# A change to a kernel

A Trainium2 kernel in raw Bass. Each change is traced through the code before it is run; then its result is given, and at the end why.

## The inputs

From the reference program:

~~~python
kernel_name = 'mk_prb_d1_jaxref_r8_7a5701'
~~~

The reference program's inputs, by name, type and shape:

~~~text
L0_attn_x: float32 [16, 512, 128]
L0_attn_Wqkv: float32 [128, 384]
L0_attn_bqkv: float32 [384]
L0_attn_Wout: float32 [128, 128]
L0_attn_bout: float32 [128]
L0_ffn_router_w1: float32 [128, 128]
L0_ffn_router_w2: float32 [128, 16]
L0_ffn_w1: float32 [16, 128, 256]
L0_ffn_w2: float32 [16, 128, 256]
L0_ffn_w3: float32 [16, 256, 128]
~~~

## The kernel

This version passes the check below.

~~~python
from collections import namedtuple
from contextlib import ExitStack
import numpy as np
import concourse.bass as bass
from concourse import mybir
F32 = mybir.dt.float32
BF16 = mybir.dt.bfloat16
I32 = mybir.dt.int32
U32 = mybir.dt.uint32
ALU = mybir.AluOpType
ACT = mybir.ActivationFunctionType
AX_X = mybir.AxisListType.X
P = 128
HEADS = 16
HD = 8
CAP = 32
LN_EPS = 1e-5
W_EPS = 1e-9
DMA = 16
G = 4
KB = 4
Q_PARTS = (0, 1, 2, 0, 1, 0)
K_PARTS = (0, 0, 0, 1, 1, 2)
SCORE_ROWS = 96
STACK_ROWS = 98
TASK_AT = {0: "c0", 1: "q", 2: "k", 3: "v", 4: "c1", 5: "xe", 6: "gate0", 7: "value0", 8: "c2", 9: "o",
           10: "gate1", 11: "value1", 12: "c3", 13: "y"}
PROLOGUE = ["bias", "q", "k", "v", "c", "route"]
Batch = namedtuple("Batch", "n par first last")
def constants(S):
    theta = (10000.0 ** (-np.arange(0, HD, 2, dtype=np.float32) / HD)).astype(np.float32)
    freqs = np.arange(S, dtype=np.float32)[:, None] * theta[None, :]
    emb = np.concatenate([np.sin(freqs), np.cos(freqs)], axis=-1).astype(np.float32)
    table = np.zeros((P, S + P + 2), np.float32)
    table[:, :S] = np.repeat(emb.T, HEADS, axis=0)
    table[:, S:S + P] = np.eye(P, dtype=np.float32)
    for t in range(2):
        table[:, S + P + t] = S * (8 * t + np.arange(P) // 16)
    return table
def attention_and_experts(nc, x, Wqkv, bqkv, Wout, bout, rw1, rw2, w1, w2, w3, table, fill, out):
    B, S, D = x.shape
    E, _, FF = w1.shape
    T = S // P
    NF = FF // P
    assert (D, S, T, E, B, NF) == (P, 512, KB, 16, 16, 2)
    SCALE = float(HD) ** -0.5
    rows = x.rearrange("b s d -> (b s) d")
    out_rows = out.rearrange("b s d -> (b s) d")
    xn_rows = nc.dram_tensor("xn_rows", (B * S, D), F32).ap()
    xT_dram = nc.dram_tensor("xT_dram", (B * P, S), F32).ap()
    logits_dram = nc.dram_tensor("logits_dram", (B * E, S), F32).ap()
    split_dram = nc.dram_tensor("split_dram", (2, 2, 3, P, S), BF16).ap()
    o_dram = nc.dram_tensor("o_dram", (2, HEADS, HD + 1, S), F32).ap()
    rden_dram = nc.dram_tensor("rden_dram", (2, HEADS, S), F32).ap()
    with ExitStack() as ctx:
        def sb(name, shape, dt=F32):
            return ctx.enter_context(nc.sbuf_tensor(name, shape, dt))
        def sem(name):
            return ctx.enter_context(nc.semaphore(name))
        consts = sb("consts", [P, S + P + 2])
        emb = consts[:, 0:S]
        ident = consts[:, S:S + P]
        row_base = consts[:, S + P:S + P + 2]
        wqkv = sb("wqkv", [P, 3 * D])
        wqk = sb("wqk", [P, 2, D])
        wo = sb("wo", [P, D])
        rw1_sb = sb("rw1_sb", [P, P])
        rw2_sb = sb("rw2_sb", [P, E])
        bias_row = sb("bias_row", [1, 3 * D])
        bqk_row = sb("bqk_row", [1, 2, D])
        one = sb("one", [1, 1])
        bqk = sb("bqk", [P, 2])
        bv_all = sb("bv_all", [P, D])
        bout_all = sb("bout_all", [P, D])
        xb = sb("xb", [P, 2, T, D])
        xT = sb("xT", [P, 4, S])
        stats = sb("stats", [P, 2, T, 6])
        mean = sb("mean", [P, 2, T])
        apart = sb("apart", [P, 2, T])
        var_in = sb("var_in", [P, 2, T])
        pace = sb("pace", [P, 1])
        var_eps = sb("var_eps", [P, 2, T])
        minus_half = sb("minus_half", [P, T])
        rstd = sb("rstd", [P, 2, T])
        rt = sb("rt", [P, 2, S])
        rh = sb("rh", [P, 2, S])
        lg = sb("lg", [E, 2, S])
        router = sb("router", [P, 2, S])
        etop = sb("etop", [P, 2, CAP])
        rmax = sb("rmax", [P, 2])
        zsum = sb("zsum", [P, 2])
        tsum = sb("tsum", [P, 2])
        vals = sb("vals", [P, 2, CAP])
        idx = sb("idx", [P, 2, CAP], U32)
        route_in = sb("route_in", [P, 4, CAP])
        idx_all = sb("idx_all", [P, E * T], I32)
        w_all = sb("w_all", [P, E * T])
        idx_now = sb("idx_now", [P, 2, T], I32)
        q_stack = sb("q_stack", [P, 2, HEADS, S], BF16)
        k_stack = sb("k_stack", [P, 2, HEADS, S], BF16)
        full = sb("full", [P, 2, S])
        rest = sb("rest", [P, 2, S])
        split = sb("split", [P, 2, 3, S], BF16)
        v_ones = sb("v_ones", [P, 2, KB, HEADS, 32])
        mx = sb("mx", [P, 2, 16])
        cmax = sb("cmax", [16, 2, 2, P], BF16)
        probsT = sb("probsT", [P, 8, S])
        xt = probsT[:, 0:4, :].rearrange("p a (t d) -> p a t d", t=T)
        xn = probsT[:, 4:8, :].rearrange("p a (t d) -> p a t d", t=T)
        oT = sb("oT", [P, 2, S])
        num = sb("num", [P, S])
        den = sb("den", [P, S // 8])
        rden = sb("rden", [P, S // 8])
        rden_all = sb("rden_all", [P, S])
        onorm = sb("onorm", [P, S])
        att = sb("att", [P, T, D])
        w12 = sb("w12", [P, 2, 2, FF])
        w3_sb = sb("w3_sb", [P, 2, NF, D])
        xg = sb("xg", [P, 2, T, D])
        xe = sb("xe", [P, S])
        th = sb("th", [P, S])
        gated = sb("gated", [P, S])
        hT = sb("hT", [P, NF, S])
        ys = sb("ys", [P, T, D])
        psum = ctx.enter_context(nc.psum_tensor("psum", [P, 8, 512], F32))
        SM, ST, PV, MISC = (0, 1, 2), (3, 4, 5), 6, 7
        misc = psum[:, MISC, :]
        consts_in = sem("consts_in")
        weights_in = sem("weights_in")
        wo_in = sem("wo_in")
        ones_set = sem("ones_set")
        v_ones_set = sem("v_ones_set")
        half_set = sem("half_set")
        paced = sem("paced")
        fill_in = [sem("fill_in0"), sem("fill_in1")]
        wqk_made = sem("wqk_made")
        x_in = [sem(f"x_in{n}") for n in range(4)]
        ln_step = sem("ln_step")
        var_made = sem("var_made")
        rstd_made = sem("rstd_made")
        xn_made = sem("xn_made")
        xb_made = sem("xb_made")
        xT_done = sem("xT_done")
        xT_kept = sem("xT_kept")
        xT_made = sem("xT_made")
        hid_done = sem("hid_done")
        rt_made = sem("rt_made")
        rh_made = sem("rh_made")
        lg_done = sem("lg_done")
        lg_made = sem("lg_made")
        xn_out = [sem(f"xn_out{n}") for n in range(4)]
        xT_out = [sem(f"xT_out{n}") for n in range(4)]
        lg_out = [sem("lg_out0"), sem("lg_out1")]
        xb_out = [sem("xb_out0"), sem("xb_out1")]
        lg_in = [sem("lg_in0"), sem("lg_in1")]
        route_step = sem("route_step")
        exp_made = sem("exp_made")
        idx_copied = sem("idx_copied")
        xT_in = [sem("xT_in0"), sem("xT_in1")]
        w_in = [sem("w_in0"), sem("w_in1")]
        high_done = sem("high_done")
        middle_done = sem("middle_done")
        sub_done = sem("sub_done")
        split_out = sem("split_out")
        stacks_in = sem("stacks_in")
        sm_done = sem("sm_done")
        max_done = sem("max_done")
        chi_made = sem("chi_made")
        cmax_in = sem("cmax_in")
        st_done = sem("st_done")
        exp_done = sem("exp_done")
        pv_done = sem("pv_done")
        oT_made = sem("oT_made")
        oT_out = [sem("oT_out0"), sem("oT_out1")]
        num_in = sem("num_in")
        den_in = sem("den_in")
        rden_made = sem("rden_made")
        rden_out = sem("rden_out")
        rden_in = sem("rden_in")
        norm_made = sem("norm_made")
        misc_done = sem("misc_done")
        misc_free = sem("misc_free")
        th_made = sem("th_made")
        gathered = [sem("gathered0"), sem("gathered1")]
        added = sem("added")
        def after(eng, semaphore, count):
            if not (isinstance(count, int) and count <= 0):
                eng.wait_ge(semaphore, count)
        def through(b, par, per=DMA):
            return (b - par) * (per // 2) + per
        def before(b, par, per=DMA):
            return (b - par) * (per // 2)
        def ring(g, i, j):
            k = 16 * g + 4 * i + j
            return (k % 3 if k < 62 else (0, 2)[k - 62]), {62: 2, 63: 4, 0: 2, 1: 4}.get(k, 3)
        def among_first(b, number):
            return isinstance(b, int) and b < number
        def is_row(b, number):
            return isinstance(b, int) and b == number
        def after_all(eng, semaphores, count):
            for semaphore in semaphores:
                eng.wait_ge(semaphore, count)
        def tasks(bt):
            names = list(TASK_AT.values())
            if bt.first:
                names.remove("o")
            if bt.last:
                names = [n for n in names if n not in ("q", "k", "v", "c3")]
            return names
        def task_no(bt, name):
            if bt is None:
                return PROLOGUE.index(name)
            start = len(PROLOGUE) if bt.first else len(PROLOGUE) + len(TASK_AT) * bt.n - 1
            return start + tasks(bt).index(name)
        def batches(eng, body):
            body(Batch(0, 0, True, False))
            body(Batch(1, 1, False, False))
            with eng.Fori(1, B // 2 - 1) as i:
                body(Batch(2 * i, 0, False, False))
                body(Batch(2 * i + 1, 1, False, False))
            body(Batch(B - 2, 0, False, False))
            body(Batch(B - 1, 1, False, True))
        def phase1(body, b=None):
            for u in range(4):
                body(u if b is None else b + u, u % 2, u)
        def ahead(b, u):
            return b * (DMA // 4) + (DMA - u * (DMA // 4))
        block = ctx.enter_context(nc.Block())
        N_CONSTS, N_WEIGHTS = 4, 3
        @block.sync
        def _(sp):
            def load_x(b, u):
                after(sp, xn_made, b - 3)
                after(sp, xb_made, b - 3)
                sp.dma_start(xt[:, u], rows[bass.ds(b * S, S), :].rearrange("(t p) d -> p t d", p=P)
                             ).then_inc(x_in[u], DMA)
            def store_row(b, par, u):
                after(sp, xn_made, b + 1)
                sp.dma_start(xn_rows[bass.ds(b * S, S), :].rearrange("(t p) d -> p t d", p=P), xn[:, u]
                             ).then_inc(xn_out[u], DMA)
                after(sp, xb_made, b + 1)
                sp.dma_start(out_rows[bass.ds(b * S, S), :].rearrange("(t p) d -> p t d", p=P), xb[:, par]
                             ).then_inc(xb_out[par], DMA)
                after(sp, xT_made, b + 1)
                sp.dma_start(xT_dram[bass.ds(b * P, P), :], xT[:, u]).then_inc(xT_out[u], DMA)
            load_x(0, 0)
            sp.dma_start(consts[:], table).then_inc(consts_in, DMA)
            sp.dma_start(rw1_sb[:], rw1).then_inc(consts_in, DMA)
            sp.dma_start(rw2_sb[:], rw2).then_inc(consts_in, DMA)
            sp.dma_start(bout_all[:], bout.rearrange("(a d) -> a d", a=1).broadcast_to([P, D])).then_inc(consts_in, DMA)
            load_x(1, 1)
            sp.dma_start(wqkv[:], Wqkv).then_inc(weights_in, DMA)
            sp.dma_start(bias_row[:], bqkv.rearrange("(a d) -> a d", a=1)).then_inc(weights_in, DMA)
            sp.dma_start(bv_all[:], bqkv[2 * D:3 * D].rearrange("(a d) -> a d", a=1).broadcast_to([P, D])
                         ).then_inc(weights_in, DMA)
            load_x(2, 2)
            load_x(3, 3)
            sp.dma_start(wo[:], Wout.rearrange("(h d) n -> d h n", d=HD)).then_inc(wo_in, DMA)
            def store_parts(b, par):
                after(sp, stacks_in, 6 * DMA * (b - 1))
                after(sp, sub_done, 4 * b + 3)
                sp.dma_start(split_dram[par, 0].rearrange("q p s -> p q s"), split[:, 0]).then_inc(split_out, DMA)
                after(sp, sub_done, 4 * b + 4)
                sp.dma_start(split_dram[par, 1].rearrange("q p s -> p q s"), split[:, 1]).then_inc(split_out, DMA)
            def fill_stacks(b, par):
                after(sp, split_out, 2 * DMA * b + 2 * DMA)
                at = 0
                for part, n in enumerate((3, 2, 1)):
                    sp.dma_start(q_stack[at:at + 8 * n, par], split_dram[par, 0, 0:n].rearrange(
                        "q (d h) s -> (q d) h s", h=HEADS)).then_inc(stacks_in, DMA)
                    sp.dma_start(k_stack[at:at + 8 * n, par], split_dram[par, 1, part:part + 1].rearrange(
                        "q (d h) s -> q d h s", h=HEADS).broadcast_to([n, HD, HEADS, S])).then_inc(stacks_in, DMA)
                    at += 8 * n
            def first_rows(b, par, u):
                store_row(b, par, u)
                load_x(b + 4, u)
            def clear_unused_rows(par):
                unused = SCORE_ROWS - 8 * len(Q_PARTS)
                for stack in (q_stack, k_stack):
                    sp.dma_start(stack[SCORE_ROWS - unused:SCORE_ROWS, par].rearrange("p h s -> p (h s)"),
                                 fill[0:1, :].broadcast_to([unused, HEADS * S])).then_inc(fill_in[par], DMA)
                sp.dma_start(k_stack[SCORE_ROWS:STACK_ROWS, par].rearrange("p h s -> p (h s)"),
                             fill[1:2, :].broadcast_to([2, HEADS * S])).then_inc(fill_in[par], DMA)
            clear_unused_rows(0)
            with sp.Fori(0, 2) as i:
                phase1(first_rows, 4 * i)
            store_parts(0, 0)
            phase1(first_rows, 8)
            def load_logits(t):
                after_all(sp, lg_out, DMA * (t + 1) * B // 4)
                sp.dma_start(router[:, t], logits_dram.rearrange("(t p) s -> t p s", p=P)[t]).then_inc(lg_in[t], DMA)
            def last_rows(b, par, u):
                store_row(b, par, u)
                if u == 0:
                    load_logits(0)
                elif u == 1:
                    fill_stacks(0, 0)
            phase1(last_rows, B - 4)
            for n, w in enumerate((w1, w2)):
                sp.dma_start(w12[:, 0, n, :], w[0]).then_inc(w_in[0], DMA)
            sp.dma_start(w3_sb[:, 0], w3[0].rearrange("(f p) d -> p f d", p=P)).then_inc(w_in[0], DMA)
            clear_unused_rows(1)
            load_logits(1)
            def load_xT(b, par):
                after_all(sp, xT_out, DMA * B // 4)
                sp.dma_start(xT[:, par], xT_dram[bass.ds(b * P, P), :]).then_inc(xT_in[par], DMA)
            after(sp, hid_done, B)
            load_xT(1, 1)
            def move_cmax(v, par, gg, task):
                cp = gg % 2
                after(sp, misc_free, task + 1)
                after(sp, st_done, 16 * (v - 7))
                for r in range(2):
                    sp.dma_start(q_stack[SCORE_ROWS + r:SCORE_ROWS + r + 1, par, G * gg:G * gg + G, :].rearrange(
                        "r h (b q) -> r (h b) q", b=KB), cmax[:, cp, r, :]).then_inc(cmax_in, DMA)
            def store_oT(b, par, g):
                after(sp, oT_made, 4 * b + g + 1)
                for j in range(G):
                    sp.dma_start(o_dram[par, G * g + j], oT[32 * j:32 * j + HD + 1, g % 2, :]
                                 ).then_inc(oT_out[g % 2], DMA)
            def load_den(b, par):
                after_all(sp, oT_out, 2 * G * DMA * (b + 1))
                after(sp, rden_made, b)
                sp.dma_start(den[:], o_dram[par, :, HD].rearrange("h (c s) -> h c s", c=8)).then_inc(den_in, DMA)
                after(sp, norm_made, b)
                sp.dma_start(num[:], o_dram[par, :, 0:HD].rearrange("h d s -> d h s")).then_inc(num_in, DMA)
            def store_rden(b, par):
                after(sp, rden_made, b + 1)
                sp.dma_start(rden_dram[par].rearrange("h (c s) -> (h c) s", c=8), rden[:]).then_inc(rden_out, DMA)
            def spread_rden(b, par):
                after(sp, rden_out, DMA * (b + 1))
                sp.dma_start(rden_all[:], rden_dram[par:par + 1].broadcast_to([HD, HEADS, S])).then_inc(rden_in, DMA)
            move_cmax(0, 0, 0, task_no(None, "c"))
            def body(bt):
                b, par = bt.n, bt.par
                if not bt.last:
                    if not bt.first:
                        prev = task_no(Batch(b, par, False, False), "c0") - 1
                        after(sp, misc_done, prev + 1)
                    for n, w in enumerate((w1, w2)):
                        sp.dma_start(w12[:, 1 - par, n, :], w.rearrange("e p f -> (e p) f")[bass.ds((b + 1) * P, P), :]
                                     ).then_inc(w_in[1 - par], DMA)
                    sp.dma_start(w3_sb[:, 1 - par], w3.rearrange("e f d -> (e f) d")[bass.ds((b + 1) * FF, FF), :]
                                 .rearrange("(f p) d -> p f d", p=P)).then_inc(w_in[1 - par], DMA)
                move_cmax(4 * b + 1, par, 1, task_no(bt, "c0"))
                if not bt.first:
                    store_oT(b - 1, 1 - par, 3)
                    load_den(b - 1, 1 - par)
                if not bt.last:
                    store_parts(b + 1, 1 - par)
                if not bt.first:
                    store_rden(b - 1, 1 - par)
                move_cmax(4 * b + 2, par, 2, task_no(bt, "c1"))
                if not bt.last:
                    fill_stacks(b + 1, 1 - par)
                    if not is_row(b, B - 2):
                        after(sp, misc_done, task_no(bt, "c0"))
                        load_xT(b + 2, par)
                if not bt.first:
                    spread_rden(b - 1, 1 - par)
                store_oT(b, par, 0)
                move_cmax(4 * b + 3, par, 3, task_no(bt, "c2"))
                store_oT(b, par, 1)
                if not bt.last:
                    move_cmax(4 * b + 4, 1 - par, 0, task_no(bt, "c3"))
                store_oT(b, par, 2)
            batches(sp, body)
            store_oT(B - 1, 1, 3)
            load_den(B - 1, 1)
            store_rden(B - 1, 1)
            spread_rden(B - 1, 1)
        @block.tensor
        def _(pe):
            pe.wait_ge(consts_in, DMA * N_CONSTS)
            def logits(b, par):
                pe.wait_ge(rh_made, b + 1)
                after(pe, lg_made, b - 1)
                nc.tensor.matmul(psum[0:E, 4 + par, :], rw2_sb[:], rh[:, par], start=True, stop=True
                                 ).then_inc(lg_done, 1)
            def route_body(b, par, u):
                pe.wait_ge(xn_made, b + 1)
                after(pe, xT_made, b - 1)
                for t in range(T):
                    last = nc.tensor.transpose(psum[:, par, t * P:(t + 1) * P], xn[:, u, t, :], ident)
                last.then_inc(xT_done, 1)
                if not among_first(b, 2):
                    logits(b - 2, par)
                pe.wait_ge(xT_made, b + 1)
                after(pe, rh_made, b - 1)
                nc.tensor.matmul(psum[:, 2 + par, :], rw1_sb[:], xT[:, u], start=True, stop=True
                                 ).then_inc(hid_done, 1)
            def start_task(no):
                after(pe, misc_free, no)
            def xT_of(b, par):
                return xe[:] if is_row(b, 0) else xT[:, par]
            def project_qk(no, b, par, n):
                if n == 0 and not is_row(b, 0):
                    pe.wait_ge(xT_in[par], before(b, par) if par == 0 else through(b, par))
                start_task(no)
                nc.tensor.matmul(misc, wqk[:, n, :], xT_of(b, par), start=True, stop=True).then_inc(misc_done, 1)
            def project_v(no, b, par):
                start_task(no)
                for t in range(T):
                    last = nc.tensor.matmul(misc[:, t * P:(t + 1) * P], xT_of(b, par)[:, t * P:(t + 1) * P],
                                            wqkv[:, 2 * D:3 * D], start=True, stop=True)
                last.then_inc(misc_done, 1)
            def transpose_max(no, v, gp):
                pe.wait_ge(max_done, 16 * v + 16)
                start_task(no)
                nc.tensor.transpose(misc[0:16, 0:P], mx[:, gp, :], ident).then_inc(misc_done, 1)
            def score_for_max(b, par, g, i, j):
                n = 64 * b + 16 * g + 4 * i + j
                if (g, i, j) == (0, 0, 0):
                    pe.wait_ge(stacks_in, 6 * DMA * b + 6 * DMA)
                    if is_row(b, 1):
                        pe.wait_ge(fill_in[1], 3 * DMA)
                bank, ago = ring(g, i, j)
                after(pe, max_done, n - ago + 1)
                h = G * g + i
                nc.tensor.matmul(psum[:, SM[bank], :], q_stack[0:SCORE_ROWS, par, h, j * P:(j + 1) * P],
                                 k_stack[0:SCORE_ROWS, par, h, :], start=True, stop=True).then_inc(sm_done, 1)
            def score_for_exp(b, par, g, i, j):
                m = 64 * b + 16 * g + 4 * i + j
                if (i, j) == (0, 0):
                    pe.wait_ge(cmax_in, 2 * DMA * (4 * b + g) + 2 * DMA)
                bank, ago = ring(g, i, j)
                after(pe, exp_done, m - ago + 1)
                h = G * g + j
                nc.tensor.matmul(psum[:, ST[bank], :], k_stack[0:STACK_ROWS, par, h, i * P:(i + 1) * P],
                                 q_stack[0:STACK_ROWS, par, h, :], start=True, stop=True).then_inc(st_done, 1)
            def times_v(b, par, g, i, v_task):
                step = 16 * b + 4 * g + i
                pe.wait_ge(exp_done, 4 * step + 4)
                if (g, i) == (0, 0):
                    pe.wait_ge(misc_free, v_task + 1)
                if i == 0:
                    after(pe, oT_made, 4 * b + g)
                for j in range(G):
                    last = nc.tensor.matmul(psum[32 * j:32 * j + 32, PV, :], v_ones[:, par, i, G * g + j, :],
                                            probsT[:, 4 * (i % 2) + j, :], start=(i == 0), stop=(i == KB - 1))
                last.then_inc(pv_done, 1)
            def project_out(no, b):
                pe.wait_ge(norm_made, b + 1)
                start_task(no)
                for t in range(T):
                    last = nc.tensor.matmul(misc[:, t * P:(t + 1) * P], onorm[:, t * P:(t + 1) * P], wo[:],
                                            start=True, stop=True)
                last.then_inc(misc_done, 1)
            def first_rows(b, par, u):
                route_body(b, par, u)
                if b == 0:
                    pe.wait_ge(weights_in, DMA * N_WEIGHTS)
                    pe.wait_ge(wqk_made, 2)
                    for n in range(2):
                        last = nc.tensor.matmul(misc[:, n:n + 1], bqk_row[0:1, n, :], one[0:1, 0:1], start=True,
                                                stop=True)
                    last.then_inc(misc_done, 1)
                    pe.wait_ge(xT_kept, 1)
                elif b == 1:
                    project_qk(1, 0, 0, 0)
                elif b == 2:
                    project_qk(2, 0, 0, 1)
                elif b == 3:
                    project_v(3, 0, 0)
            phase1(first_rows)
            phase1(route_body, 4)
            with pe.Fori(2, B // 4) as i:
                phase1(route_body, 4 * i)
            logits(B - 2, 0)
            logits(B - 1, 1)
            pe.wait_ge(fill_in[0], 3 * DMA)
            for g in range(2):
                for i in range(4):
                    for j in range(4):
                        score_for_max(0, 0, g, i, j)
                if g == 0:
                    transpose_max(4, 0, 0)
            pe.wait_ge(route_step, ROUTE_STEPS)
            start_task(5)
            for n in range(4):
                last = nc.tensor.transpose(misc[0:CAP, n * P:(n + 1) * P], route_in[:, n, :], ident)
            last.then_inc(misc_done, 1)
            def body(bt):
                b, par = bt.n, bt.par
                for s in range(16):
                    g, i = divmod(s, 4)
                    for j in range(4):
                        if g < 2:
                            score_for_max(b, par, g + 2, i, j)
                        elif not bt.last:
                            score_for_max(b + 1, 1 - par, g - 2, i, j)
                        score_for_exp(b, par, g, i, j)
                        if j == 2 and s:
                            times_v(b, par, (s - 1) // 4, (s - 1) % 4,
                                    task_no(None, "v") if bt.first else v_task_of_prev(bt))
                        elif j == 2 and not bt.first:
                            times_v(b - 1, 1 - par, 3, 3, None)
                    name = TASK_AT.get(s)
                    if name not in tasks(bt):
                        continue
                    no = task_no(bt, name)
                    if name[0] == "c":
                        transpose_max(no, 4 * b + g + 1, (g + 1) % 2)
                    elif name in ("q", "k"):
                        project_qk(no, b + 1, 1 - par, "qk".index(name))
                    elif name == "v":
                        project_v(no, b + 1, 1 - par)
                    elif name == "o":
                        project_out(no, b - 1)
                    elif name == "xe":
                        pe.wait_ge(gathered[par], through(b, par, T * DMA))
                        start_task(no)
                        for t in range(T):
                            last = nc.tensor.transpose(misc[:, t * P:(t + 1) * P], xg[:, par, t, :], ident)
                        last.then_inc(misc_done, 1)
                    elif name[:-1] in ("gate", "value"):
                        n, f = (0 if name[0] == "g" else 1), int(name[-1])
                        if (n, f) == (0, 0):
                            pe.wait_ge(w_in[par], through(b, par, 3 * DMA))
                        start_task(no)
                        nc.tensor.matmul(misc, w12[:, par, n, f * P:(f + 1) * P], xe[:], start=True, stop=True
                                         ).then_inc(misc_done, 1)
                    elif name == "y":
                        start_task(no)
                        for t in range(T):
                            for f in range(NF):
                                last = nc.tensor.matmul(misc[:, t * P:(t + 1) * P], hT[:, f, t * P:(t + 1) * P],
                                                        w3_sb[:, par, f, :], start=(f == 0), stop=(f == NF - 1))
                        last.then_inc(misc_done, 1)
            pe.wait_ge(lg_made, B)
            pe.wait_ge(v_ones_set, 1)
            pe.wait_ge(wo_in, DMA)
            batches(pe, body)
            times_v(B - 1, 1, 3, 3, None)
            project_out(task_no(Batch(B - 1, 1, False, True), "y") + 1, B - 1)
        @block.scalar
        def _(act):
            def middle_part(b, n):
                act.wait_ge(sub_done, 4 * b + n + 1)
                nc.scalar.copy(split[:, n, 1, :], rest[:, n]).then_inc(middle_done, 1)
            def router_out(b, par):
                act.wait_ge(lg_done, b + 1)
                after(act, lg_out[par], before(b, par))
                nc.scalar.mul(lg[:, par], psum[0:E, 4 + par, :], 0.5).then_inc(lg_made, 1)
            def store_logits(b, par):
                act.wait_ge(lg_made, b + 1)
                act.dma_start(logits_dram[bass.ds(b * E, E), :], lg[:, par]).then_inc(lg_out[par], DMA)
            def route_body(b, par, u):
                if is_row(b, 5) or is_row(b, 6):
                    middle_part(0, b - 5)
                act.wait_ge(xT_done, b + 1)
                if is_row(b, 0):
                    nc.scalar.copy(xe[:], psum[:, par, :]).then_inc(xT_kept, 1)
                if not among_first(b, 4):
                    act.wait_ge(xT_out[u], ahead(b - 4, u))
                after(act, hid_done, b - 3)
                nc.scalar.copy(xT[:, u], psum[:, par, :]).then_inc(xT_made, 1)
                if not among_first(b, 3):
                    store_logits(b - 3, 1 - par)
                act.wait_ge(hid_done, b + 1)
                after(act, rh_made, b - 1)
                nc.scalar.activation(rt[:, par], psum[:, 2 + par, :], ACT.Tanh, scale=0.5).then_inc(rt_made, 1)
                if not among_first(b, 2):
                    router_out(b - 2, par)
            phase1(route_body)
            phase1(route_body, 4)
            with act.Fori(2, B // 4) as i:
                phase1(route_body, 4 * i)
            store_logits(B - 3, 1)
            router_out(B - 2, 0)
            store_logits(B - 2, 0)
            router_out(B - 1, 1)
            store_logits(B - 1, 1)
            def high_part(no, v, gp):
                act.wait_ge(misc_done, no + 1)
                after(act, cmax_in, 2 * DMA * (v - 1))
                nc.scalar.mul(cmax[:, gp, 0, :], misc[0:16, 0:P], -1.0).then_inc(chi_made, 1)
            def router_exp(t):
                act.wait_ge(route_step, TOP_STEPS * t + 2)
                nc.scalar.activation(full[:, t, :], router[:, t, :], ACT.Exp, bias=rmax[:, t:t + 1],
                                     accum_out=zsum[:, t:t + 1])
                act.wait_ge(route_step, TOP_STEPS * t + TOP_STEPS)
                nc.scalar.activation(etop[:, t, :], vals[:, t, :], ACT.Exp, bias=rmax[:, t:t + 1],
                                     accum_out=tsum[:, t:t + 1]).then_inc(exp_made, 1)
            router_exp(0)
            high_part(4, 0, 0)
            router_exp(1)
            def save_oT(b, g):
                act.wait_ge(pv_done, 16 * b + 4 * g + 4)
                after(act, oT_out[g % 2], G * DMA * (2 * b + g // 2))
                nc.scalar.copy(oT[:, g % 2], psum[:, PV, :]).then_inc(oT_made, 1)
            def body(bt):
                b, par = bt.n, bt.par
                for s in range(16):
                    g, i = divmod(s, 4)
                    for j in range(4):
                        m = 64 * b + 4 * s + j
                        act.wait_ge(st_done, m + 1)
                        if j == 0:
                            after(act, pv_done, 16 * b + s - 1)
                        nc.scalar.activation(probsT[:, 4 * (i % 2) + j, :], psum[:, ST[ring(g, i, j)[0]], :], ACT.Exp, scale=SCALE
                                             ).then_inc(exp_done, 1)
                        if j == 0:
                            task(bt, s - 1)
                        if (s, j) in ((3, 1), (4, 1)) and not bt.last:
                            middle_part(b + 1, s - 3)
                        if j == 2 and i == 0 and not (bt.first and g == 0):
                            save_oT(b if g else b - 1, (g - 1) % 4)
            def task(bt, s):
                b, g = bt.n, s // 4
                name = TASK_AT.get(s)
                if name not in tasks(bt):
                    return
                no = task_no(bt, name)
                if name[0] == "c":
                    high_part(no, 4 * b + g + 1, (g + 1) % 2)
                elif name == "xe":
                    act.wait_ge(misc_done, no + 1)
                    nc.scalar.copy(xe[:], misc).then_inc(misc_free, 1)
                elif name == "o":
                    act.wait_ge(misc_done, no + 1)
                    after(act, added, DMA * 5 * (b - 1))
                    nc.scalar.copy(att[:].rearrange("p t d -> p (t d)"), misc).then_inc(misc_free, 1)
                elif name[0] == "g":
                    act.wait_ge(misc_done, no + 1)
                    nc.scalar.activation(th[:], misc, ACT.Tanh, scale=0.5).then_inc(th_made, 1)
            after_all(act, xn_out, DMA * B // 4)
            batches(act, body)
            save_oT(B - 1, 3)
            no = task_no(Batch(B - 1, 1, False, True), "y") + 1
            act.wait_ge(misc_done, no + 1)
            act.wait_ge(added, DMA * 5 * (B - 1))
            nc.scalar.copy(att[:].rearrange("p t d -> p (t d)"), misc).then_inc(misc_free, 1)
        @block.vector
        def _(dve):
            nc.vector.memset(one[:], 1.0).then_inc(ones_set, 1)
            def hidden(b, par):
                dve.wait_ge(rt_made, b + 1)
                after(dve, lg_done, b - 1)
                nc.vector.scalar_tensor_tensor(rh[:, par], rt[:, par], 1.0, psum[:, 2 + par, :], ALU.add, ALU.mult
                                               ).then_inc(rh_made, 1)
            def statistics(b, par, u):
                dve.wait_ge(x_in[u], ahead(b, u))
                for t in range(T):
                    last = nc.vector.bn_stats(stats[:, par, t, :], xt[:, u, t, :])
                last.then_inc(ln_step, 1)
                dve.wait_ge(ln_step, 3 * b + 1)
                even, odd = stats[:, par, :, 0:3], stats[:, par, :, 3:6]
                nc.vector.tensor_tensor(mean[:, par], even[:, :, 1], odd[:, :, 1], ALU.add)
                nc.vector.tensor_tensor(apart[:, par], even[:, :, 1], odd[:, :, 1], ALU.subtract)
                nc.vector.tensor_tensor(var_eps[:, par], even[:, :, 2], odd[:, :, 2], ALU.add).then_inc(ln_step, 1)
                dve.wait_ge(ln_step, 3 * b + 2)
                nc.vector.tensor_scalar(mean[:, par], mean[:, par], 0.5, None, ALU.mult)
                nc.vector.scalar_tensor_tensor(apart[:, par], apart[:, par], 0.25, apart[:, par], ALU.mult, ALU.mult)
                nc.vector.tensor_scalar(var_in[:, par], var_eps[:, par], 1.0 / D, LN_EPS, ALU.mult, ALU.add
                                        ).then_inc(ln_step, 1)
                dve.wait_ge(ln_step, 3 * b + 3)
                nc.vector.tensor_tensor(var_eps[:, par], var_in[:, par], apart[:, par], ALU.add).then_inc(var_made, 1)
            def layer_norm(b, par, u):
                dve.wait_ge(rstd_made, b + 1)
                if not among_first(b, 4):
                    dve.wait_ge(xn_out[u], ahead(b - 4, u))
                after(dve, xT_done, b - 3)
                for t in range(T):
                    last = nc.vector.tensor_scalar(xn[:, u, t, :], xt[:, u, t, :], mean[:, par, t:t + 1],
                                                   rstd[:, par, t:t + 1], ALU.subtract, ALU.mult)
                last.then_inc(xn_made, 1)
            def fold_weights():
                dve.wait_ge(weights_in, DMA * N_WEIGHTS)
                for src, dst in ((wqkv, wqk), (bias_row, bqk_row)):
                    v = src[:, 0:2 * D].rearrange("p (n h d) -> p n h d", n=2, h=HEADS)
                    o = dst[:].rearrange("p n (d h) -> p n h d", d=HD)
                    for n in range(2):
                        nc.vector.tensor_tensor(o[:, n, :, 0:4], v[:, n, :, 0:4], v[:, n, :, 1::2], ALU.subtract)
                        last = nc.vector.tensor_tensor(o[:, n, :, 4:8], v[:, n, :, 4:8], v[:, n, :, 0::2], ALU.add)
                    last.then_inc(wqk_made, 1)
            def scale_and_rotate(no, b, n):
                dve.wait_ge(misc_done, no + 1)
                after(dve, sub_done, 4 * (b - 1) + n + 1)
                nc.vector.scalar_tensor_tensor(full[:, n], misc, bqk[:, n:n + 1], emb, ALU.add, ALU.mult
                                               ).then_inc(misc_free, 1)
                dve.wait_ge(misc_free, no + 1)
                after(dve, split_out, 2 * DMA * b)
                nc.vector.tensor_copy(split[:, n, 0, :], full[:, n]).then_inc(high_done, 1)
            def save_v(no, b, par):
                dve.wait_ge(misc_done, no + 1)
                after(dve, pv_done, 16 * (b - 1))
                nc.vector.tensor_tensor(
                    v_ones[:, par, :, :, 0:HD], misc.rearrange("p (k h d) -> p k h d", k=KB, h=HEADS),
                    bv_all[:].rearrange("p (a h d) -> p a h d", a=1, h=HEADS).broadcast_to([P, KB, HEADS, HD]),
                    ALU.add).then_inc(misc_free, 1)
            def maximum(b, g, i, j):
                n = 64 * b + 16 * g + 4 * i + j
                dve.wait_ge(sm_done, n + 1)
                nc.vector.tensor_reduce(mx[:, g % 2, 4 * i + j:4 * i + j + 1], psum[:, SM[ring(g, i, j)[0]], :], AX_X, ALU.max
                                        ).then_inc(max_done, 1)
            def low_part(no, v, gp):
                dve.wait_ge(chi_made, v + 1)
                nc.vector.scalar_tensor_tensor(cmax[:, gp, 1, :], misc[0:16, 0:P], -1.0, cmax[:, gp, 0, :],
                                               ALU.mult, ALU.subtract).then_inc(misc_free, 1)
            def invert_den(b):
                dve.wait_ge(den_in, DMA * (b + 1))
                after(dve, rden_out, DMA * b)
                nc.vector.reciprocal(rden[:], den[:]).then_inc(rden_made, 1)
            def normalise(b):
                dve.wait_ge(num_in, DMA * (b + 1))
                dve.wait_ge(rden_in, DMA * (b + 1))
                nc.vector.tensor_tensor(onorm[:], num[:], rden_all[:], ALU.mult).then_inc(norm_made, 1)
            def route_body(b, par, u):
                statistics(b, par, u)
                if not among_first(b, 3):
                    hidden(b - 3, 1 - par)
                if not is_row(b, 0):
                    layer_norm(b - 1, 1 - par, (u - 1) % 4)
                if is_row(b, 1):
                    fold_weights()
                if is_row(b, 2):
                    dve.wait_ge(misc_done, 1)
                    nc.vector.tensor_copy(bqk[:], misc[:, 0:2]).then_inc(misc_free, 1)
                elif is_row(b, 3):
                    dve.wait_ge(misc_free, 1)
                    scale_and_rotate(1, 0, 0)
                elif is_row(b, 4):
                    scale_and_rotate(2, 0, 1)
                elif is_row(b, 5):
                    save_v(3, 0, 0)
            phase1(route_body)
            phase1(route_body, 4)
            with dve.Fori(2, B // 4) as i:
                phase1(route_body, 4 * i)
            hidden(B - 3, 1)
            layer_norm(B - 1, 1, 3)
            steps = [0]
            def chain(ins):
                steps[0] += 1
                ins.then_inc(route_step, 1)
                dve.wait_ge(route_step, steps[0])
            def next_eight(t, r):
                if r == 0:
                    dve.wait_ge(lg_in[t], DMA)
                source = router if r == 0 else rest
                top = vals[:, t, 8 * r:8 * r + 8]
                chain(nc.vector.max(top, source[:, t, :]))
                if r == 0:
                    chain(nc.vector.tensor_scalar(rmax[:, t:t + 1], vals[:, t, 0:1], -1.0, None, ALU.mult))
                chain(nc.vector.max_index(idx[:, t, 8 * r:8 * r + 8], top, source[:, t, :]))
                if r < CAP // 8 - 1:
                    chain(nc.vector.match_replace(rest[:, t, :], top, source[:, t, :], -3.0e38))
            def weights(t):
                chain(nc.vector.tensor_scalar(route_in[:, t, :], idx[:, t, :], row_base[:, t:t + 1], None, ALU.add))
                dve.wait_ge(exp_made, t + 1)
                chain(nc.vector.scalar_tensor_tensor(tsum[:, t:t + 1], zsum[:, t:t + 1], W_EPS, tsum[:, t:t + 1],
                                                     ALU.mult, ALU.add))
                chain(nc.vector.reciprocal(tsum[:, t:t + 1], tsum[:, t:t + 1]))
                chain(nc.vector.tensor_scalar(route_in[:, 2 + t, :], etop[:, t, :], tsum[:, t:t + 1], None, ALU.mult))
            next_eight(0, 0)
            hidden(B - 2, 0)
            hidden(B - 1, 1)
            next_eight(0, 1)
            next_eight(0, 2)
            next_eight(0, 3)
            for g in range(2):
                for i in range(4):
                    for j in range(4):
                        maximum(0, g, i, j)
                if g == 0:
                    low_part(4, 0, 0)
            for r in range(CAP // 8):
                next_eight(1, r)
            assert steps[0] == 2 * TOP_STEPS
            weights(0)
            weights(1)
            assert steps[0] == ROUTE_STEPS
            dve.wait_ge(misc_done, 6)
            for bl in range(4):
                for n, dst in ((0, idx_all), (1, w_all)):
                    src = misc[0:CAP, 2 * n * P:2 * (n + 1) * P].rearrange("c (t r e) -> c e t r", t=4, r=4)[:, :, :, bl]
                    last = nc.vector.tensor_copy(dst[32 * bl:32 * bl + 32, :].rearrange("c (e t) -> c e t", e=E), src)
            last.then_inc(misc_free, 1)
            def body(bt):
                b, par = bt.n, bt.par
                for s in range(16):
                    g, i = divmod(s, 4)
                    for j in range(4):
                        if g < 2:
                            maximum(b, g + 2, i, j)
                        elif not bt.last:
                            maximum(b + 1, g - 2, i, j)
                        if j == 1:
                            task(bt, s - 1)
                        if j == 3 and s == 3 and not bt.first:
                            invert_den(b - 1)
                        if j == 3 and s == 8 and not bt.first:
                            after(dve, misc_done, task_no(bt, "c0"))
                            normalise(b - 1)
            def task(bt, s):
                b, par, g = bt.n, bt.par, s // 4
                name = TASK_AT.get(s)
                if name not in tasks(bt):
                    return
                no = task_no(bt, name)
                if name[0] == "c":
                    low_part(no, 4 * b + g + 1, (g + 1) % 2)
                elif name == "q":
                    scale_and_rotate(no, b + 1, 0)
                elif name == "k":
                    scale_and_rotate(no, b + 1, 1)
                elif name == "v":
                    save_v(no, b + 1, 1 - par)
                elif name[0] == "g":
                    dve.wait_ge(th_made, 2 * b + int(name[-1]) + 1)
                    nc.vector.scalar_tensor_tensor(gated[:], th[:], 1.0, misc, ALU.add, ALU.mult
                                                   ).then_inc(misc_free, 1)
                elif name[:-1] == "value":
                    dve.wait_ge(misc_done, no + 1)
                    nc.vector.scalar_tensor_tensor(hT[:, int(name[-1]), :], misc, 0.5, gated[:], ALU.mult,
                                                   ALU.mult).then_inc(misc_free, 1)
                elif name == "y":
                    dve.wait_ge(misc_done, no + 1)
                    after(dve, added, DMA * 5 * b)
                    nc.vector.tensor_tensor(
                        ys[:], misc.rearrange("p (t d) -> p t d", t=T),
                        w_all[:, bass.ds(b * T, T)].rearrange("p (t a) -> p t a", a=1).broadcast_to([P, T, D]),
                        ALU.mult).then_inc(misc_free, 1)
            batches(dve, body)
            invert_den(B - 1)
            normalise(B - 1)
        @block.gpsimd
        def _(pool):
            def pool_after(semaphore, count, nth):
                after(pool, semaphore, count)
                after(pool, paced, nth)
                nc.gpsimd.tensor_tensor(pace[:], minus_half[:, 0:1], minus_half[:, 0:1], ALU.add
                                        ).then_inc(paced, 1)
            nc.gpsimd.memset(minus_half[:], -0.5).then_inc(half_set, 1)
            pool.wait_ge(half_set, 1)
            def route_body(b, par, u):
                after(pool, var_made, b + 1)
                nc.gpsimd.tensor_tensor(rstd[:, par], var_eps[:, par], minus_half[:], ALU.pow).then_inc(rstd_made, 1)
                if is_row(b, 0):
                    pool.wait_ge(consts_in, DMA * N_CONSTS)
                for row, n, part in ((4, 0, 1), (5, 1, 1), (6, 0, 2), (7, 1, 2)):
                    if is_row(b, row):
                        subtract(0, n, part)
                after(pool, x_in[u], ahead(b, u))
                after(pool, xb_out[par], before(b, par))
                nc.gpsimd.tensor_tensor(xb[:, par], xt[:, u], bout_all[:].rearrange("p (a d) -> p a d", a=1)
                                        .broadcast_to([P, T, D]), ALU.add).then_inc(xb_made, 1)
            def subtract(b, n, part):
                after(pool, high_done if part == 1 else middle_done, 2 * b + n + 1)
                if part == 1:
                    nc.gpsimd.tensor_tensor(rest[:, n], full[:, n], split[:, n, 0, :], ALU.subtract
                                            ).then_inc(sub_done, 1)
                else:
                    nc.gpsimd.tensor_tensor(split[:, n, 2, :], rest[:, n], split[:, n, 1, :], ALU.subtract
                                            ).then_inc(sub_done, 1)
            def four_subtractions(b):
                for part in (1, 2):
                    for n in range(2):
                        subtract(b, n, part)
            def gather(b, par, nth):
                nc.gpsimd.tensor_copy(idx_now[:, par], idx_all[:, bass.ds(b * T, T)]).then_inc(idx_copied, 1)
                pool_after(idx_copied, b + 1, nth)
                for t in range(T):
                    nc.gpsimd.indirect_dma_start(xg[:, par, t, :], None, xn_rows, bass.IndirectOffsetOnAxis(
                        ap=idx_now[:, par, t:t + 1], axis=0)).then_inc(gathered[par], DMA)
            def add_expert(b, par, nth):
                for t in range(T):
                    nc.gpsimd.indirect_dma_start(out_rows, bass.IndirectOffsetOnAxis(
                        ap=idx_now[:, par, t:t + 1], axis=0), ys[:, t, :], None, compute_op=ALU.add
                    ).then_inc(added, DMA)
                    pool_after(added, DMA * 5 * b + DMA * (t + 1), nth + t)
            def add_attention(b, nth):
                pool.dma_start(out_rows[bass.ds(b * S, S), :].rearrange("(t p) d -> p t d", p=P), att[:],
                               accum_op=ALU.add).then_inc(added, DMA)
                pool_after(added, DMA * 5 * b + DMA * 5, nth)
            phase1(route_body)
            phase1(route_body, 4)
            with pool.Fori(2, B // 4) as i:
                phase1(route_body, 4 * i)
            for par in range(2):
                last = nc.gpsimd.memset(v_ones[:, par, :, :, HD:32], 1.0)
            last.then_inc(v_ones_set, 1)
            pool_after(misc_free, 6, 0)
            for par in range(2):
                pool.wait_ge(xn_out[par], DMA * B // 4)
                pool_after(xn_out[2 + par], DMA * B // 4, 2 * par + 1)
                pool_after(xb_out[par], DMA * B // 2, 2 * par + 2)
            gather(0, 0, 5)
            def body(bt):
                b, par = bt.n, bt.par
                nth = 7 + 9 * (b - 1)
                if not bt.last:
                    four_subtractions(b + 1)
                if bt.first:
                    gather(1, 1, 6)
                    return
                pool_after(misc_free, task_no(bt, "c0"), nth)
                add_expert(b - 1, 1 - par, nth + 1)
                pool_after(misc_free, task_no(bt, "o") + 1, nth + 5)
                add_attention(b - 1, nth + 6)
                if not bt.last:
                    pool_after(misc_done, task_no(bt, "c0"), nth + 7)
                    gather(b + 1, 1 - par, nth + 8)
            batches(pool, body)
            end = task_no(Batch(B - 1, 1, False, True), "y") + 1
            nth = 7 + 9 * (B - 1) - 2
            pool_after(misc_free, end, nth)
            add_expert(B - 1, 1, nth + 1)
            pool_after(misc_free, end + 1, nth + 5)
            add_attention(B - 1, nth + 6)
TOP_STEPS = 3 * (CAP // 8)
ROUTE_STEPS = 2 * (TOP_STEPS + 4)
def v_task_of_prev(bt):
    order = [n for n in TASK_AT.values()]
    if isinstance(bt.n, int) and bt.n == 1:
        return len(PROLOGUE) + order.index("v")
    return len(PROLOGUE) + len(TASK_AT) * (bt.n - 1) - 1 + order.index("v")
_INS = ['L0_attn_x', 'L0_attn_Wqkv', 'L0_attn_bqkv', 'L0_attn_Wout', 'L0_attn_bout', 'L0_ffn_router_w1',
        'L0_ffn_router_w2', 'L0_ffn_w1', 'L0_ffn_w2', 'L0_ffn_w3']
def kernel(**inputs):
    import numpy as _np
    import concourse.bacc as _bacc
    import ml_dtypes
    from concourse import mybir as _mybir
    from concourse.bass_utils import run_bass_kernel_spmd as _run
    nc = _bacc.Bacc("TRN2", target_bir_lowering=False, num_devices=1)
    arrays, args = {}, []
    for name in _INS:
        a = _np.ascontiguousarray(inputs[name])
        arrays[f"in_{name}_dram"] = a
        args.append(nc.dram_tensor(f"in_{name}_dram", a.shape, _mybir.dt.from_np(a.dtype), kind="ExternalInput").ap())
    shape = inputs['L0_attn_x'].shape
    arrays["table_dram"] = constants(shape[1])
    args.append(nc.dram_tensor("table_dram", arrays["table_dram"].shape, F32, kind="ExternalInput").ap())
    arrays["fill_dram"] = _np.repeat(_np.array([[0], [1], [1]], dtype=ml_dtypes.bfloat16), HEADS * shape[1], axis=1)
    args.append(nc.dram_tensor("fill_dram", arrays["fill_dram"].shape, BF16, kind="ExternalInput").ap())
    args.append(nc.dram_tensor("out_dram", shape, F32, kind="ExternalOutput").ap())
    attention_and_experts(nc, *args)
    r = _run(nc, [arrays], core_ids=[0])
    return r.results[0]["out_dram"]
~~~

## The check

Each version is built for the chip and then run in the instruction-level simulator with its race detector on. The run must end, and the outputs must be finite and agree with the reference within bounds. A version can fail by a data race, a semaphore race, a deadlock, NaN or inf, wrong values, a read of memory that it has not written, or a refusal by the build. The simulator fills memory that was never written with NaN and refuses most reads of bytes that still belong to an earlier tile. The race detector takes semaphore waits and drains, with what follows from them, as order. Queue order serves between TensorE's matmuls and transposes, except in the row-tile case below; on another engine it does not order a compute instruction's write after an earlier compute instruction's read, whatever the distance. It also counts as data races, when nothing orders them, two engines on one PSUM bank and 32-partition quadrant, reads included; two matmuls from different row tiles of one tiling mode into one bank and quadrant; and two Pool instructions in which different Q7 cores both read or both write the same 16 partitions, the cores being counted from each operand's start partition. A wait on an engine's compute instruction covers its earlier compute instructions. Most reads of SBUF or PSUM bytes last written under another tensor's name are refused, padding included.

## Change 1, to the kernel above

~~~diff
--- before.py
+++ after.py
@@ -81,6 +81,7 @@
         pace = sb("pace", [P, 1])
         var_eps = sb("var_eps", [P, 2, T])
         minus_half = sb("minus_half", [P, T])
+        offset = sb("offset", [P, 2, T])
         rstd = sb("rstd", [P, 2, T])
         rt = sb("rt", [P, 2, S])
         rh = sb("rh", [P, 2, S])
@@ -138,7 +139,9 @@
         ln_step = sem("ln_step")
         var_made = sem("var_made")
         rstd_made = sem("rstd_made")
+        offset_made = sem("offset_made")
         xn_made = sem("xn_made")
+        xn_half = sem("xn_half")
         xb_made = sem("xb_made")
         xT_done = sem("xT_done")
         xT_kept = sem("xT_kept")
@@ -227,15 +230,18 @@
             return b * (DMA // 4) + (DMA - u * (DMA // 4))
         block = ctx.enter_context(nc.Block())
         N_CONSTS, N_WEIGHTS = 4, 3
+        ACT_TILES = 2
         @block.sync
         def _(sp):
             def load_x(b, u):
                 after(sp, xn_made, b - 3)
+                after(sp, xn_half, b - 3)
                 after(sp, xb_made, b - 3)
                 sp.dma_start(xt[:, u], rows[bass.ds(b * S, S), :].rearrange("(t p) d -> p t d", p=P)
                              ).then_inc(x_in[u], DMA)
             def store_row(b, par, u):
                 after(sp, xn_made, b + 1)
+                after(sp, xn_half, b + 1)
                 sp.dma_start(xn_rows[bass.ds(b * S, S), :].rearrange("(t p) d -> p t d", p=P), xn[:, u]
                              ).then_inc(xn_out[u], DMA)
                 after(sp, xb_made, b + 1)
@@ -379,6 +385,7 @@
                                  ).then_inc(lg_done, 1)
             def route_body(b, par, u):
                 pe.wait_ge(xn_made, b + 1)
+                pe.wait_ge(xn_half, b + 1)
                 after(pe, xT_made, b - 1)
                 for t in range(T):
                     last = nc.tensor.transpose(psum[:, par, t * P:(t + 1) * P], xn[:, u, t, :], ident)
@@ -548,6 +555,11 @@
             def route_body(b, par, u):
                 if is_row(b, 5) or is_row(b, 6):
                     middle_part(0, b - 5)
+                act.wait_ge(offset_made, b + 1)
+                for t in range(T - ACT_TILES, T):
+                    last = nc.scalar.activation(xn[:, u, t, :], xt[:, u, t, :], ACT.Identity, bias=offset[:, par, t:t + 1],
+                                                scale=rstd[:, par, t:t + 1])
+                last.then_inc(xn_half, 1)
                 act.wait_ge(xT_done, b + 1)
                 if is_row(b, 0):
                     nc.scalar.copy(xe[:], psum[:, par, :]).then_inc(xT_kept, 1)
@@ -661,7 +673,9 @@
                 if not among_first(b, 4):
                     dve.wait_ge(xn_out[u], ahead(b - 4, u))
                 after(dve, xT_done, b - 3)
-                for t in range(T):
+                nc.vector.scalar_tensor_tensor(offset[:, par], mean[:, par], -1.0, rstd[:, par], ALU.mult, ALU.mult
+                                               ).then_inc(offset_made, 1)
+                for t in range(T - ACT_TILES):
                     last = nc.vector.tensor_scalar(xn[:, u, t, :], xt[:, u, t, :], mean[:, par, t:t + 1],
                                                    rstd[:, par, t:t + 1], ALU.subtract, ALU.mult)
                 last.then_inc(xn_made, 1)
~~~

### Trace

1. The diff, hunk by hunk.
- Buffers: a new `offset` of [P, 2, T] F32, 32 bytes per partition, indexed by `par` and tile.
- Semaphores: new `offset_made` and `xn_half`.
- `ACT_TILES = 2`, a Python constant.
- SP `load_x`: an added wait `xn_half` ≥ b-3 before `xt[:, u]` is reloaded.
- SP `store_row`: an added wait `xn_half` ≥ b+1 before `xn[:, u]` is stored.
- PE `route_body`: an added wait `xn_half` ≥ b+1 before the transposes.
- ACT `route_body`: waits `offset_made` ≥ b+1. Two Identity activations then write `xn[:, u, 2:4]` from `xt[:, u, 2:4]`, with bias `offset[:, par, t]` and scale `rstd[:, par, t]`. The second one increments `xn_half`.
- DVE `layer_norm`: writes `offset[:, par]` = -mean·rstd and increments `offset_made`. Its own loop shrinks to t = 0, 1.

2. Operands and arithmetic. The Trainium skill's ScalarE page gives an ACTIVATE as func(scale·in + bias), with scale and bias allowed as [128,1] per-partition pointers. So x·rstd + (-mean·rstd) equals (x - mean)·rstd, and two roundings differ at fp32 size only. All operands are fp32 in SBUF and start at partition 0. The DVE instruction has two [P, 4] inputs and an immediate of -1.0. Legality and values close; the growth is 32 bytes.

3. Is every input written before ACT reads it? For row 0, DVE does `statistics(0)` (waits `x_in[0]` ≥ 16), then `layer_norm(0)` inside `route_body(1)` (waits `rstd_made` ≥ 1), then writes `offset[:, 0]`. ACT waits `offset_made` ≥ 1. That wait covers DVE's earlier instructions and what they waited for, so `xt[:, 0]`, `rstd[:, 0]` and `offset[:, 0]` are all there. `mean` was scaled before `dve.wait_ge(ln_step, 3 * b + 3)`, so the new DVE read of it is also ordered. Closed.

4. Is the `xn` slot free when ACT writes it? For row 4, slot 0, DVE waits `xn_out[0]` ≥ ahead(0, 0) = 16 and `xT_done` ≥ 1 before the `offset` instruction. ACT inherits both through `offset_made` ≥ 5. Row 4k+u follows the same pattern. Closed.

5. Readers of `xn` and reloads of `xt`. PE waits `xn_made` and `xn_half` at b+1, and so does SP's store. `load_x(4, 0)` waits `xn_half` ≥ 1, which is row 0's ACT read. Later, `probsT` covers these bytes: ACT runs `after_all(act, xn_out, ...)`, and the stores behind it waited `xn_half` for every row, so ACT's reads and writes there are finished. Closed.

6. Can the new waits form a cycle? ACT row b waits for DVE `layer_norm(b)`, which sits in `route_body(b+1)` after `hidden(b-2)`. That one waits `rt_made` ≥ b-1, which is ACT row b-2. `statistics(b+1)` needs `load_x(b+1)`, which waits for row b-3 on ACT. PE row b needs ACT row b's half, and `logits(b-2)` needs `hidden(b-2)`, which DVE issues before `layer_norm(b)`. `middle_part(0, 0)` on ACT in row 5 needs Pool's row-4 subtraction, hence DVE's `scale_and_rotate(1, 0, 0)` from row 3. For the last row, `hidden(B - 3, 1)` and `layer_norm(B - 1, 1, 3)` follow the loop. Every dependency points back to earlier work; no cycle.

7. Is `offset[:, par]` rewritten before ACT has read it? Row L rewrites row L-2's slot. Before `layer_norm(L)`, DVE issues `hidden(L-2)`, which does `dve.wait_ge(rt_made, L-1)`. The tanh of ACT row L-2 comes after its Identity activations, so the wait covers the reads. L = 2: `hidden(0)` waits `rt_made` ≥ 1. Middle L = 8: `hidden(6)` waits 7. Last L = 15: `hidden(13)` waits 14. Closed.

8. Who overwrites `rstd[:, par]`, which ACT now also reads? Pool does, with `nc.gpsimd.tensor_tensor(rstd[:, par], var_eps[:, par], minus_half[:], ALU.pow)`, and the only wait before it in its row is `after(pool, var_made, b + 1)`. Formerly the sole reader was DVE's `layer_norm(b-2)`. `var_made` ≥ b+1 comes from `statistics(b)`, which DVE issues after `layer_norm(b-2)`, so that wait covered the read. The ACT read is a separate reader. Does anything in that chain follow ACT row b-2?

9. Row 2 by hand. Pool's write of `rstd[:, 0]` needs `var_made` ≥ 3.
- DVE up to `statistics(2)`: `statistics(0)`, `statistics(1)`, `layer_norm(0)`, `fold_weights`, `statistics(2)`. Its waits are `x_in[0..2]`, `ln_step`, `rstd_made` ≥ 1 and `weights_in`. `hidden` has not started, since `among_first(b, 3)` holds.
- `load_x(2, 2)` carries no wait, because b-3 is negative.
- Pool's earlier waits: `half_set`, `var_made` 1 and 2, `consts_in`, `x_in[0]`, `x_in[1]`; `xb_out` counts are 0.

None of these descends from an ACT instruction. ACT's row-0 activations read `rstd[:, 0, 2:4]` after `offset_made` ≥ 1, and Pool can write the same bytes for row 2 with no order against them.

10. Does a middle row order it? Row b = 8: Pool has waited `xb_out` in row 7 for row 5's store, and SP waited `xn_half` ≥ 6 before that store, so ACT rows up to 5 are covered. DVE's `hidden(4)` in row 7 covers ACT row 4. ACT row 6, the reader of that slot, is covered by neither. The gap persists one row short in steady state.

11. Could `rstd_made` or another semaphore serve instead? `rstd_made` orders Pool's write before the reads of it by DVE and, through `offset_made`, by ACT; it does not order Pool's next write after them. `xn_half` is waited for by SP and PE only, and their results reach Pool a row too late, as in step 10. The question of step 8 stays open into a failure: an unordered write after read between Pool and ACT on SBUF.

12. Weighing. Values, slots, `offset` reuse and progress hold. The one fault is `rstd[:, par]`: Pool's row-b write against ACT's row b-2 read, first at row 2. It does not depend on actual timing, because between Pool and ACT the detector counts only waits and drains and what follows from them, and it precedes any effect on values. Forecast: a data race on `rstd`.

Verdict before the run: it fails with a data race (chance of passing: 4 in 100).

### Result

The version failed with a data race.

~~~text
RaceCondition: Single-core race (core 0)
WRITE(rstd) without proper synchronization with prior op READ(rstd) which is Activation instruction #1, but this WRITE is only synchronized with Activation instructions through #0.
Prior Instruction I-4104 : ACT Activation wait:S[offset_made]>=1 out=[dt.float32@probsT_set+2304:[[4096, 128], [1, 128]]] in=[dt.float32@probsT_set+256:[[4096, 128], [1, 128]], dt.float32@offset_set+2:[[8, 128], [1, 1]], dt.float32@rstd_set+2:[[8, 128], [1, 1]], 0] func=ActivationFunctionType.Identity 
Current Instruction I-7722 :  PL TensorTensor wait:S[var_made]>=3 out=[dt.float32@rstd_set:[[8, 128], [1, 4]]] in=[dt.float32@var_eps_set:[[8, 128], [1, 4]], dt.float32@minus_half_set:[[4, 128], [1, 4]]] op=AluOpType.pow  update:S[rstd_made]++1
~~~

## Trying a fix

Steps 8 and 9 found this fault. The current instruction is Pool's row-2 `ALU.pow` into `rstd[:, 0]` at `var_made` >= 3; the prior one is row 0's second `Identity`, Activation #1, reading element 2. Pool is ordered only through #0, so it needs `xn_half` >= b - 1.

~~~diff
--- before.py
+++ after.py
@@ -851,4 +851,5 @@
             def route_body(b, par, u):
                 after(pool, var_made, b + 1)
+                after(pool, xn_half, b - 1)
                 nc.gpsimd.tensor_tensor(rstd[:, par], var_eps[:, par], minus_half[:], ALU.pow).then_inc(rstd_made, 1)
                 if is_row(b, 0):
~~~

Count b - 1 covers both ACT reads of row b - 2, the last users of that `rstd` slot; rows 0 and 1 need no wait. The risk is a cycle: ACT row b - 2 needs `layer_norm(b-2)` and Pool's row b - 2, and `middle_part` in row 5 needs only Pool's row 4, which waits for ACT row 2. All point backwards. The `offset` slot is guarded by `hidden`. A fault behind this one remains possible but unlikely. Chance of passing: 93 in 100.

The patched version passed the check.

The pass confirms that the added wait cures the race; the patched version was not run on a chip. The count is exact. It gives up Pool's freedom to compute `rstd` ahead of ACT's row b - 2; the same wait in DVE's `statistics` before `var_made` would also serve. The try's "row 0's second `Identity`" is false: element 2 is t = 2, the first of the two.

## Why change 1 failed

The stated check takes semaphore waits, with what follows from them, as order. In the passing kernel the reader was DVE's `layer_norm(b-2)`, issued before `statistics(b)`, and that made `var_made` sufficient. A chip could be harmed: the Trainium skill's architecture page says engines run in parallel and synchronize only through semaphores, so a late ACT could read row 2's `rstd`. Not run there.

The trace in hindsight. Steps 8 and 9 decided it. Step 9's wait list checks: `hidden` has not started before `statistics(2)`, and `load_x(2, 2)` waits for nothing. Step 10's middle row also recounts: `xb_out[1]` in row 7 covers row 5's store, `hidden(4)` covers ACT row 4, and ACT row 6 stays uncovered; the message shows row 2, and the middle row was not run by itself. Step 6, no cycle, fits the patched version's pass, which only adds a wait. Step 7, `offset` safe, recounts, but the pass does not test it alone: the added wait also reaches `layer_norm` through `rstd_made`.

To carry over. When part of an engine's work moves to another engine, list every buffer the moved instructions read, and check that each later writer is ordered after the new reader, by its own wait or through a chain of waits, since a wait that reached the old reader through its own engine's order may not reach the new one.
